# A change to a kernel

A Trainium2 kernel in raw Bass. Each change is traced through the code before it is run; then its result is given, and at the end why.

## The inputs

From the reference program:

~~~python
kernel_name = 'mk_prb_d2_jaxref_r8_741ee9'
~~~

The reference program's inputs, by name, type and shape:

~~~text
L0_attn_x: float32 [4, 1024, 128]
L0_attn_wq: float32 [128, 128]
L0_attn_bq: float32 [128]
L0_attn_wk: float32 [128, 128]
L0_attn_bk: float32 [128]
L0_attn_wv: float32 [128, 128]
L0_attn_bv: float32 [128]
L0_attn_wo: float32 [128, 128]
L0_attn_bo: float32 [128]
L0_ffn_router_w: float32 [7, 128]
L0_ffn_routing_bias: float32 [7]
L0_ffn_sw1: float32 [352, 128]
L0_ffn_sw2: float32 [128, 352]
L0_ffn_sw3: float32 [352, 128]
L0_ffn_ew1: float32 [7, 352, 128]
L0_ffn_ew2: float32 [7, 128, 352]
L0_ffn_ew3: float32 [7, 352, 128]
L1_attn_w_in: float32 [384, 128]
L1_attn_b_in: float32 [384]
L1_attn_w_out: float32 [128, 128]
L1_attn_b_out: float32 [128]
L1_ffn_theta: float32 [128, 128]
L1_ffn_phi: float32 [128, 128]
L1_ffn_theta_noise: float32 [128, 128]
L1_ffn_phi_noise: float32 [128, 128]
~~~

## The kernel

This version passes the check below. Parts that the changes do not touch are left out, as marked.

~~~python
from contextlib import ExitStack
import concourse.bass as bass
import numpy as np
from concourse import mybir
F32 = mybir.dt.float32
BF16 = mybir.dt.bfloat16
I32 = mybir.dt.int32
U32 = mybir.dt.uint32
ALU = mybir.AluOpType
ACT = mybir.ActivationFunctionType
AX = mybir.AxisListType.X
P = 128
B, N, D = 4, 1024, 128
H = 16
HD = D // H
NT = N // P
HEADS = B * H
GROUP = 4
GROUPS = HEADS // GROUP
PER_BATCH = H // GROUP
# ... lines 21 to 24 left out
CH = NT
# ... lines 26 to 31 left out
SCALE1 = float(1.0 / np.sqrt(HD))
# ... lines 33 to 36 left out
PAIRS_OF_JOBS = (JOBS + 1) // 2
FIRST_JOBS, LAST_JOBS = 3, 12
TILES = JOBS * (LAST_JOBS - FIRST_JOBS + 1)
PLACES = TILES - SHARED
# ... lines 41 to 52 stand in the diff
    "early": {"full": {"wq0": D, "wk0": D, "wv0": D, "blk": 64, "rw": E, "bq0": 1, "bk0": 1},
              "rows": {"bv0": D}},
    "fixed": {"full": {"ident": P, "desc": E}, "rows": {"rb": E}},
    "late": {"full": {"wo0": D, "wq1": D, "wk1": D, "wv1": D, "wo1": D, "bq1": 1, "bk1": 1},
             "rows": {"bo0": D, "bv1": D, "bo1": D}},
    "limit": {"full": {"gq1": D, "gk1": D, "heads": D, "hq1": 1, "hk1": 1}},
# ... lines 59 to 61 left out
HALVES = [slice(0, 512), slice(512, 1024)]
def bcast(ap, axis, n):
    return ap.unsqueeze(axis).to_broadcast([*ap.shape[:axis], n, *ap.shape[axis:]])
class Chain:
    def __init__(self, eng, sem, base=0):
        self.eng, self.sem, self.count = eng, sem, base
    def step(self, instruction):
        instruction.then_inc(self.sem, 1)
        self.count += 1
    def wait(self):
        self.eng.wait_ge(self.sem, self.count)
# ... lines 73 to 100 stand in the diff
                eng.wait_ge(self.free[slot], turn)
def build(nc, d):
    with ExitStack() as ctx, ExitStack() as scores_ctx, ExitStack() as room:
        left = lambda n, s, t=F32: ctx.enter_context(nc.sbuf_tensor(n, s, t))
        right = lambda n, s, t=F32: room.enter_context(nc.sbuf_tensor(n, s, t, side="right"))
        sem = lambda n: nc.alloc_semaphore(name=n)
# ... lines 107 to 116 left out
        ident = fixed["ident"]
        LG, odds, WT = left("LG", [P, B * NT, E]), left("odds", [P, B * NT, E]), left("WT", [P, B * NT, 2])
        pos, expert = left("pos", [P, B * NT], U32), left("expert", [1, TILES], I32)
        flag, within, counted_in = left("flag", [1, 1], I32), left("within", [P, 4]), left("counted_in", [1, 1])
        columns = left("columns", [P, 6])
        ones_col, power, bq0s, mcol, top, neg = (columns[:, i:i + 1] for i in range(6))
# ... lines 123 to 126 left out
        den = [left(f"den{i}", [P, GROUP, NT]) for i in range(2)]
        wsum = [left(f"wsum{i}", [P, GROUP, NT]) for i in range(2)]
        zeros = attg[:, :, :].rearrange("p t w -> p (t w)")
        scores = lambda n, s, t=F32: scores_ctx.enter_context(nc.sbuf_tensor(n, s, t))
        S = [scores(f"scores{i}", [P, CH * N]) for i in range(GROUP - 1)]
# ... lines 132 to 140 left out
        with ExitStack() as own:
            late_room = lambda n, s, t=F32: own.enter_context(nc.sbuf_tensor(n, s, t))
            EX = [late_room(f"exp{i}", [P, 2, N]) for i in range(NT // 2)]
            X = [None] + [late_room(f"X{b}", [P, NT, D]) for b in range(1, B)]
            V1 = [None] + [late_room(f"V{b}", [P, NT, D]) for b in range(1, B)]
            mag = [None] + [late_room(f"mag{b}", [P, NT, D]) for b in range(1, B)]
            fatt = late_room("fatt", [P, N])
# ... lines 148 to 161 left out
        X[0] = right("X0", [P, NT, D])
        at, att_t = right("at", [P, NT, D]), right("att_t", [P, N])
        late = packed("late", right)
        cs = right("cs", [P, 2 * D])
        V1[0] = right("V0", [P, NT, D])
# ... lines 167 to 174 left out
        psum = lambda c, n, s: c.enter_context(nc.psum_tensor(n, s, F32))
        ring = [psum(ctx, f"ring{i}", [P, N]) for i in range(RING)]
        with ExitStack() as own:
            pvb = [psum(own, f"pvb{i}", [P, 512]) for i in range(2)]
        with ExitStack() as own:
            aux = psum(own, "aux", [P, N])
        angles_in, early_in, fixed_in, limit_in, rows_in, cs_stored = (
            sem(n) for n in ("angles_in", "early_in", "fixed_in", "limit_in", "rows_in", "cs_stored"))
        reduced, trig_done, filled_const, ones_made, ones_stored, places_clear, zeroed, scaled = (
            sem(n) for n in ("reduced", "trig_done", "filled_const", "ones_made", "ones_stored", "places_clear",
# ... lines 185 to 191 stand in the diff
        var_ready, std_ready, xn_ready = (sem(n) for n in ("var_ready", "std_ready", "xn_ready"))
        sq_ready, q_split, k_split, sump_ready = (
            sem(n) for n in ("sq_ready", "q_split", "k_split", "sump_ready"))
        root_first, gram_half, turn_half, q_heads, q_rest, k_heads, squares, sum_heads = (
            sem(n) for n in ("root_first", "gram_half", "turn_half", "q_heads", "q_rest", "k_heads", "squares",
                             "sum_heads"))
        q_half, k_half, sum_half = (sem(n) for n in ("q_half", "k_half", "sum_half"))
        first_rows, first_sums, ang_steps = (sem(n) for n in ("first_rows", "first_sums", "ang_steps"))
        q_stored, k_stored, sum_stored, v_stored = (
            sem(n) for n in ("q_stored", "k_stored", "sum_stored", "v_stored"))
        stk_in = [sem(f"stk_in{i}") for i in range(2)]
        val_in = [sem(f"val_in{i}") for i in range(GROUP)]
        root_done, exp_done, pv_done, ot_ready, turned, rden_ready, att_ready, att_out = (
            sem(n) for n in ("root_done", "exp_done", "pv_done", "ot_ready", "turned", "rden_ready", "att_ready",
                             "att_out"))
        router_in, clipped, odds_ready, chosen, routed, tok_in, placed = (
            sem("r_" + n) for n in ("router_in", "clipped", "odds_ready", "chosen", "routed", "tok_in", "placed"))
        w_in, w_rest, xj_in, h1_done, gate_done, tanh_done, part_done, hid_done, y_out, y_stored = (
            sem("j_" + n) for n in ("w_in", "w_rest", "xj_in", "h1_done", "gate_done", "tanh_done", "part_done",
                                    "hid_done", "y_out", "y_stored"))
        late_in, X_in, at_in, ysh_in, yro_in = (sem("b_" + n) for n in ("late_in", "X_in", "at_in", "ysh_in", "yro_in"))
        based, att_added, shared_added, routed_added, var1, std1, xn1_ready, biased = (
            sem("b_" + n) for n in ("based", "att_added", "shared_added", "routed_added", "var", "std", "xn", "biased"))
        q_split1, k_split1, q_stored1, k_stored1, v1_out, mixed, mag_half = (
            sem("b_" + n) for n in ("q_split", "k_split", "q_stored", "k_stored", "v", "mixed", "mag_half"))
        zeroed1, exp1_done, summed, inv_done, w_done, weighed = (
            sem("a1_" + n) for n in ("zeroed", "exp", "summed", "inv", "w", "weighed"))
        stk1_in = [sem(f"stk1_in{i}") for i in range(GROUP)]
        mag_root, mag_added, f_added, out_done = (sem("f_" + n) for n in ("mag_root", "mag_added", "added", "out"))
        g_in, g_s, g_copied, g_root, g_max, g_exp, g_turn, g_pt, g_pv, g_rd, g_att, g_out, g_slot = (
            sem("g_" + n) for n in ("in", "s", "copied", "root", "max", "exp", "turn", "pt", "pv", "rd", "att",
                                    "out", "slot"))
# ... lines 224 to 230 stand in the diff
                sp.wait_ge(xg_stored[b % 2], 16 * (b // 2))
                o.emptied(sp, ("turn0", b - 2))
            sp.dma_start(x0[b % 2][:, :, :], rows_of("x", b * N, N)).then_inc(x_in[b % 2], 16)
        def load_first_tokens(sp):
            for i, done in enumerate((x_in[0], x_half)):
                sp.dma_start(x0[0][:, 4 * i:4 * i + 4, :], rows_of("x", i * 4 * P, 4 * P)).then_inc(done, 16)
        def store_tokens(sp, b):
            sp.wait_ge(xn_ready, NT * (b + 1))
            sp.dma_start(rows_of("xg", b * N, N), x0[b % 2][:, :, :]).then_inc(xg_stored[b % 2], 16)
        def store_stack(sp, layer, side, parts, b, done, lo=0, hi=P):
# ... lines 241 to 246 left out
        def store_sums(sp, b, done, lo=0, hi=H):
            sum_rows = d["sums0"][b * H + lo:b * H + hi]
            sp.dma_start(sum_rows[:, 0:3, 0, :], sump[lo:hi, :, :]).then_inc(done, 16)
            sp.dma_start(sum_rows[:, 3:6, 1, :], sump[32 + lo:32 + hi, :, :]).then_inc(done, 16)
# ... lines 251 to 290 left out
            tile = o.begin(pe, ("turn0", b))
# ... lines 292 to 354 left out
            tile = o.filled(dve, ("turn0", b))
            nc.vector.tensor_copy(xt0[:], tile).then_inc(o.release(("turn0", b)), 1)
# ... lines 357 to 387 left out
        def pool_qk0(pool, o, chain, b):
# ... lines 389 to 392 left out
            nc.gpsimd.tensor_tensor(sk[:], kf0[:], kf0[:], ALU.mult).then_inc(sq_ready, 1)
# ... lines 394 to 397 left out
        def pool_sums0(pool, o, chain, b):
            o.emptied(pool, ("sums0", b))
            pool.wait_ge(sum_stored, 32 * b)
            pool_split0(pool, chain, sums[:], sump, sump_ready)
        def act_first(act, o):
# ... lines 403 to 409 stand in the diff
                                 ).then_inc(o.release(("turn0", 0)), 1)
            act.wait_ge(scaled, 1)
            tile = o.filled(act, ("q0", 0))
            for cols in HALVES:
                nc.scalar.activation(qp0[:, 0, cols], tile[:, cols], ACT.Identity, bias=bq0s).then_inc(q_heads, 1)
            nc.scalar.activation(sq[:, HALVES[1]], tile[:, HALVES[1]], ACT.Square, bias=bq0s).then_inc(squares, 1)
            act.wait_ge(q_rest, 1)
            nc.scalar.activation(sq[:, HALVES[0]], tile[:, HALVES[0]], ACT.Square, bias=bq0s).then_inc(squares, 1)
            tile = o.filled(act, ("k0", 0))
            nc.scalar.activation(sk[:, HALVES[0]], tile[:, HALVES[0]], ACT.Square, bias=early["bk0"]).then_inc(squares, 1)
            act.wait_ge(k_heads, 1)
            nc.scalar.activation(sk[:, HALVES[1]], tile[:, HALVES[1]], ACT.Square, bias=early["bk0"]).then_inc(squares, 1)
# ... lines 422 to 492 left out
        def pe_values0(pe, group, place, j):
            if j == 0:
                pe.wait_ge(val_in[place], 16 * (group + 1))
                if place >= 2:
                    pe.wait_ge(att_ready, GROUP * group + place - 1)
                elif group:
                    pe.wait_ge(att_ready, GROUP * (group - 1) + place + 3)
                else:
                    pe.wait_ge(filled_const, 2)
                pe.wait_ge(exp_done, GROUP * group + place + 1)
            for c in range(4):
                mm = nc.tensor.matmul(pvb[place % 2][32 * c:32 * c + VW, 0:256], val[place][:, j, :],
                                      S[place][:, j * N + c * 256:j * N + (c + 1) * 256],
                                      start=(j == 0), stop=(j == CH - 1))
            mm.then_inc(pv_done, 1)
        def pe_turn_out0(pe, group, place):
            pe.wait_ge(ot_ready, GROUP * group + place + 1)
            for t in range(2):
                mm = nc.tensor.transpose(pvb[place % 2][:, 256 + t * P:256 + (t + 1) * P],
                                         ot[:, t * P:(t + 1) * P], ident)
            mm.then_inc(turned, 1)
# ... lines 514 to 542 left out
        def act_first_root(act, o, place):
            for j in range(1, CH, 2):
                o.emptied(act, ("qk", 0, place, j))
                part = S[place][:, (j - 1) * N:(j + 1) * N]
# ... lines 547 to 560 left out
        def part(rows, *shape):
# ... lines 562 to 803 left out
        def load_shared(sp, b):
            if b:
                sp.wait_ge(q_split1, b)
            sp.dma_start(ysh[:, :, :], rows_of("yg", b * N, N)).then_inc(ysh_in, 16)
# ... lines 808 to 814 left out
        def pool_base(pool, b):
            pool.wait_ge(late_in, 48)
            pool.wait_ge(X_in, 16 * (b + 1))
            nc.gpsimd.tensor_tensor(X[b][:, :, :], X[b][:, :, :], bcast(late["bo0"], 1, NT), ALU.add).then_inc(based, 1)
        def pe_turn_att(pe, o, b, slot):
            tile = o.begin(pe, ("aturn", b), slot)
            pe.wait_ge(at_in, 64 * (b + 1))
            for t in range(NT):
# ... lines 823 to 829 stand in the diff
            nc.vector.tensor_copy(att_t[:], tile).then_inc(o.release(("aturn", b)), 1)
        def pe_project_att(pe, o, b, slot):
            tile = o.begin(pe, ("awo", b), slot)
            pe.wait_ge(late_in, 48)
            o.emptied(pe, ("aturn", b))
            for t in range(NT):
                mm = nc.tensor.matmul(tile[:, t * P:(t + 1) * P], att_t[:, t * P:(t + 1) * P], late["wo0"],
# ... lines 837 to 843 stand in the diff
            dve.wait_ge(based, b + 1)
            nc.vector.tensor_tensor(X[b][:, :, :], X[b][:, :, :], tile.rearrange("p (t c) -> p t c", c=D), ALU.add
                                    ).then_inc(o.release(("awo", b)), 1)
# ... lines 847 to 868 left out
        def dve_normalise1(dve, o, b, t):
# ... lines 870 to 872 left out
            nc.vector.tensor_scalar(xn1[:, t, :], X[b][:, t, :], mv[:, t, 0:1], rstd[:, t:t + 1],
                                    ALU.subtract, ALU.mult).then_inc(xn1_ready, 1)
        def pool_bias(pool, b):
            pool.wait_ge(xn1_ready, NT * (b + 1))
            nc.gpsimd.tensor_tensor(X[b][:, :, :], X[b][:, :, :], bcast(late["bo1"], 1, NT), ALU.add).then_inc(biased, 1)
        def pe_turn1(pe, o, b, slot):
            tile = o.begin(pe, ("turn1", b), slot)
            for t in range(NT):
                pe.wait_ge(xn1_ready, NT * b + t + 1)
# ... lines 882 to 888 stand in the diff
            nc.vector.tensor_copy(xt1[:], tile).then_inc(o.release(("turn1", b)), 1)
        def pe_project1(pe, o, b, name, slot):
            tile = o.begin(pe, (name + "1", b), slot)
            o.emptied(pe, ("turn1", b))
            for cols in HALVES:
# ... lines 894 to 900 stand in the diff
            nc.vector.tensor_scalar(qf1, tile, late["bq1"], None, ALU.add).then_inc(o.release(("q1", b)), 1)
        def pool_split_q1(pool, o, chain, b):
            o.emptied(pool, ("q1", b))
            pool.wait_ge(q_stored1, 48 * b)
            pool_split0(pool, chain, qf1, qp1, q_split1)
        def dve_keep_k1(dve, o, b):
            tile = o.filled(dve, ("k1", b))
            nc.vector.tensor_scalar(kf1, tile, late["bk1"], None, ALU.add).then_inc(o.release(("k1", b)), 1)
# ... lines 909 to 921 left out
        def pe_value1(pe, o, b, slot):
            tile = o.begin(pe, ("v1", b), slot)
            for t in range(NT):
                mm = nc.tensor.matmul(tile[:, t * P:(t + 1) * P], xt1[:, t * P:(t + 1) * P], late["wv1"],
# ... lines 926 to 932 stand in the diff
            nc.vector.tensor_tensor(V1[b][:, :, :], tile.rearrange("p (t c) -> p t c", c=D),
                                    bcast(late["bv1"], 1, NT), ALU.add).then_inc(o.release(("v1", b)), 1)
        def pe_mix(pe, o, b, i, slot):
            tile = o.begin(pe, ("mix", b, i), slot)
            for t in range(4):
                mm = nc.tensor.matmul(tile[:, t * 256:(t + 1) * 256], xt1[:, (4 * i + t) * P:(4 * i + t + 1) * P],
# ... lines 939 to 945 stand in the diff
            dve.wait_ge(mag_half, 2 * b + i)
            parts = tile.rearrange("p (t a c) -> p t a c", a=2, c=D)
            nc.vector.tensor_copy(ri, parts).then_inc(o.release(("mix", b, i)), 1)
        def pool_powers(pool, o, chain, b, i):
            o.emptied(pool, ("mix", b, i))
            chain.step(nc.gpsimd.tensor_tensor(ri, ri, ri, ALU.mult))
# ... lines 952 to 960 left out
        def wait_prepared1(sp, b):
            sp.wait_ge(q_stored1, 48 * (b + 1))
            sp.wait_ge(k_stored1, 48 * (b + 1))
        def load_stack1(sp, n, done):
            sp.dma_start(stk1[n % GROUP][0:SUM_ROW], d["stack1"][n * HD:(n + 1) * HD].rearrange("e r s t -> (e r) s t")
                         ).then_inc(done, 16)
        def scores1(out, place, i):
            for cols in HALVES:
                mm = nc.tensor.matmul(out[:, cols], stk1[place][:, Q, i * P:(i + 1) * P], stk1[place][:, K, cols],
                                      start=True, stop=True)
            return mm
        def pe_scores1(pe, o, n, i):
            if i == 0:
# ... lines 974 to 1015 stand in the diff
            for t in range(NT):
# ... lines 1017 to 1023 stand in the diff
            nc.vector.tensor_copy(fatt[:], tile).then_inc(o.release(("fturn", b)), 1)
        def pe_project_end(pe, o, b, slot):
            tile = o.begin(pe, ("fwo", b), slot)
            o.emptied(pe, ("fturn", b))
            for t in range(NT):
                mm = nc.tensor.matmul(tile[:, t * P:(t + 1) * P], fatt[:, t * P:(t + 1) * P], late["wo1"],
# ... lines 1030 to 1068 stand in the diff
                nc.scalar.activation(mag[b][:, :, :], mag[b][:, :, :], ACT.Sqrt).then_inc(mag_root, 1)
        def pool_add_magnitudes(pool, o, b, after_end):
            pool.wait_ge(mag_root, b + 1)
            if after_end:
                o.emptied(pool, ("fwo", b))
            else:
                pool.wait_ge(biased, b + 1)
            nc.gpsimd.tensor_tensor(X[b][:, :, :], X[b][:, :, :], mag[b][:, :, :], ALU.add).then_inc(mag_added, 1)
        def store_result(sp, b):
            sp.dma_start(d["out"][b * N:(b + 1) * N, :].rearrange("(t p) c -> p t c", p=P), X[b][:, :, :]
                         ).then_inc(out_done, 16)
        def general0(eng, which):
# ... lines 1081 to 1084 left out
            with eng.Fori(0, GROUPS) as u:
                with eng.Fori(0, GROUP) as h:
# ... lines 1087 to 1103 left out
                    for i in range(NT) if which in ("pe", "act", "dve") else ():
# ... lines 1105 to 1138 left out
                        if which == "act":
# ... lines 1140 to 1142 left out
                            nc.scalar.activation(S[0][:, 0:N], S[0][:, 0:N], ACT.Exp, bias=mcol,
                                                 scale=-1.0).then_inc(g_exp, 1)
        def general1(eng, which, u):
            for h in range(GROUP):
                n = u * GROUP + h
                if which == "sp":
                    eng.wait_ge(zeroed1, GROUP)
                    if u:
                        eng.wait_ge(weighed, u)
                    load_stack1(eng, n, g1_in)
                for i in range(NT):
                    k = n * NT + i
                    if which == "pe":
                        if i == 0:
                            eng.wait_ge(g1_in, 16 * GROUP * (u + 1))
                        if k:
                            eng.wait_ge(g1_exp, k)
                        scores1(ring[0][:], h, i).then_inc(g1_s, 1)
                    if which == "dve":
                        eng.wait_ge(g1_s, k + 1)
                        nc.vector.tensor_reduce(top, ring[0][:], axis=AX, op=ALU.max).then_inc(g1_max, 1)
                        eng.wait_ge(g1_max, k + 1)
                        nc.vector.tensor_scalar(neg, top, -SCALE1, None, ALU.mult).then_inc(g1_neg, 1)
                        eng.wait_ge(g1_exp, k + 1)
                    if which == "act":
                        eng.wait_ge(g1_neg, k + 1)
                        if h == 0 and i == 0 and u >= 2:
                            eng.wait_ge(weighed, u - 1)
# ... lines 1171 to 1185 stand in the diff
        def pe_prepare1(pe, o, b):
            at_once(pe_turn1(pe, o, b, None))
            for name in "qk":
                at_once(pe_project1(pe, o, b, name, None))
            at_once(pe_value1(pe, o, b, None))
# ... lines 1191 to 1227 left out
        def _(pe):
# ... lines 1229 to 1238 left out
            nc.tensor.matmul(tile[:, 512:516], limit["heads"], sizes[:], start=True, stop=True).then_inc(ring_full, 1)
            pe.wait_ge(fixed_in, 16)
            pe_turn0(pe, o, 0)
            pe.wait_ge(scaled, 1)
            pe_project0(pe, o, 0, "q")
# ... lines 1244 to 1250 stand in the diff
            def general(pe):
                o = general_order
                for s in range(CHG):
                    pe_scores0(pe, o, 0, *divmod(s, CH))
# ... lines 1255 to 1263 left out
                pe.wait_ge(g_att, NT * HEADS + 1)
# ... lines 1265 to 1284 left out
            def fast(pe):
                o = fast_order
                for r in range(GROUPS):
# ... lines 1288 to 1322 left out
                        pe_rank(pe, o)
                    if r == ATT1_ROUND:
                        at_once(pe_turn_att(pe, o, 0, None))
# ... lines 1326 to 1343 stand in the diff
                            if s == FTURN_AT:
                                turn_end = pe_turn_end(pe, o, b - 1, AUX)
                            if s in (FTURN_AT, FTURN_AT + 2):
                                next(turn_end)
                            if s == FWO_AT:
                                project_end = pe_project_end(pe, o, b - 1, AUX)
                            if FWO_AT <= s < FWO_AT + 4:
                                next(project_end)
                        if b + 1 < B:
                            if s == ATURN_AT:
                                if b == 0:
                                    pe.wait_ge(att_ready, HEADS)
# ... lines 1356 to 1362 left out
                            if s == TURN1_AT:
                                turn = pe_turn1(pe, o, b + 1, AUX)
# ... lines 1365 to 1372 left out
                            if s in (K1_AT, K1_AT + 2):
                                next(project_k)
                            if s == V1_AT:
                                value = pe_value1(pe, o, b + 1, AUX)
                            if V1_AT <= s < V1_AT + 4:
                                next(value)
# ... lines 1379 to 1390 stand in the diff
        general_order, fast_order = orders
        @block.sync
        def _(sp):
            load_first_tokens(sp)
            sp.dma_start(fixed["full"][:], d["fixed_full"]).then_inc(fixed_in, 16)
            load_tokens(sp, first_order, 1)
# ... lines 1397 to 1449 left out
            def fast(sp):
# ... lines 1451 to 1506 left out
                sp.wait_ge(zeroed1, GROUP)
                store_prepared_q1(sp, 0)
                store_prepared_k1(sp, 0)
# ... lines 1510 to 1516 stand in the diff
                            sp.wait_ge(pv_done, CHG * GROUPS)
                        load_residual(sp, b + 1)
                        load_attention(sp, b + 1)
                        load_shared(sp, b + 1)
                    if h == STORE1_HEAD and b + 1 < B:
# ... lines 1522 to 1538 stand in the diff
            act.dma_start(early["full"][:], d["early_full"]).then_inc(early_in, 16)
            act.dma_start(limit["full"][:], d["limit_full"]).then_inc(limit_in, 16)
            for i, (a, b) in enumerate((("theta", "theta_noise"), ("phi", "phi_noise"))):
                act.dma_start(ang[:, i, :], d[a]).then_inc(angles_in, 16)
                act.dma_start(noise[:, i, :], d[b]).then_inc(angles_in, 16)
            act_first(act, first_order)
# ... lines 1545 to 1557 left out
            def fast(act):
                o = fast_order
                sines(act)
                for r in range(GROUPS):
                    for place in range(GROUP):
                        act_root(act, o, r, place) if r else act_first_root(act, o, place)
                    for place in range(GROUP):
                        if place == 2:
                            if r == FIRST_JOBS - 1:
                                act_odds(act)
# ... lines 1568 to 1578 stand in the diff
            rows = early["rows"]
            pool.dma_start(rows[:], d["early_rows"].to_broadcast([P, rows.shape[1]])).then_inc(rows_in, 16)
            rows = fixed["rows"]
# ... lines 1582 to 1687 left out
        def _(dve):
# ... lines 1689 to 1735 left out
            tile = first_order.filled(dve, ("count", 0))
# ... lines 1737 to 1757 left out
            def turn1(o, chain, b):
# ... lines 1759 to 1808 left out
            def fast(dve):
                o, chain = fast_order, Chain(dve, dve_steps, done)
                for r in range(GROUPS):
# ... lines 1812 to 1845 left out
                    if r == TURN1_ROUND:
                        turn1(o, chain, 0)
                for place in range(GROUP - 1):
                    dve_take_out(dve, GROUPS - 1, place)
# ... lines 1850 to 1857 stand in the diff
                            dve_divide(dve, GROUPS - 1, GROUP - 1)
                        if b + 1 < B:
                            if s == ATURN_AT + 2:
                                dve_keep_att(dve, o, b + 1)
                            if s == AWO_AT + 3:
# ... lines 1863 to 1875 left out
                            if s == Q1_AT + 2:
                                dve_keep_q1(dve, o, b + 1)
                            if s == K1_AT + 2:
                                dve_keep_k1(dve, o, b + 1)
                            if s in SPLIT1_AT:
# ... lines 1881 to 1899 stand in the diff
           L0_ffn_sw3, L0_ffn_ew1, L0_ffn_ew2, L0_ffn_ew3, L1_attn_w_in, L1_attn_b_in,
           L1_attn_w_out, L1_attn_b_out, L1_ffn_theta, L1_ffn_phi, L1_ffn_theta_noise,
           L1_ffn_phi_noise):
    import concourse.bacc as bacc
    from concourse.bass_utils import run_bass_kernel_spmd
    w_in = np.asarray(L1_attn_w_in).reshape(H, 3, HD, D)
# ... lines 1906 to 1941 left out
        for kind, widths in kinds.items():
# ... lines 1943 to 1946 left out
    for layer in "01":
        d["stack" + layer] = nc.dram_tensor("stack" + layer, (HEADS * HD, len(PAIRS), 2, N), BF16,
                                            kind="Internal").ap()
# ... lines 1950 to 1959 left out
~~~

## The check

Each version is built for the chip and then run in the instruction-level simulator with its race detector on. The run must end, and the outputs must be finite and agree with the reference within bounds. A version can fail by a data race, a semaphore race, a deadlock, NaN or inf, wrong values, a read of memory that it has not written, or a refusal by the build. The simulator fills memory that was never written with NaN and refuses most reads of bytes that still belong to an earlier tile.

## Change 1, to the kernel above

~~~diff
--- before.py
+++ after.py
@@ -41,12 +41,21 @@
 assert PLACES >= SHARED + E - 1
 CLEARS = [(0, 20), (20, PLACES)]
 ROUTED_JOBS = FIRST_JOBS + SHARED // JOBS
+LAST_PARTS = [(0, 4), (4, 6), (6, 8)]
 def sum_by_act(n, i):
     s = n % H * NT + i
-    return n < HEADS - H and 12 <= s < 124 and s % 4 == 1
+    return n < HEADS - H and 12 <= s < 124 and s % 4 == 1 or n >= HEADS - GROUP and i >= LAST_PARTS[-1][0]
+LAST_GROUP = (H - GROUP) * NT
+def tile_at(b, s):
+    if b < B - 1 or s < LAST_GROUP:
+        return b * H + s // NT, s % NT
+    s -= LAST_GROUP
+    lo, hi = next((lo, hi) for lo, hi in LAST_PARTS if s < GROUP * hi)
+    head, i = divmod(s - GROUP * lo, hi - lo)
+    return HEADS - GROUP + head, lo + i
 FOLDS = [0]
 for tile_number in range(HEADS * NT):
-    FOLDS.append(FOLDS[-1] + (not sum_by_act(tile_number // NT, tile_number % NT)))
+    FOLDS.append(FOLDS[-1] + (not sum_by_act(*tile_at(*divmod(tile_number, H * NT)))))
 RING = 3
 AUX = 3
 PACKS = {
@@ -73,28 +82,31 @@
 class Order:
     def __init__(self, full, free, tiles):
         self.full, self.free, self.tiles = full, free, tiles
-        self.made, self.turn, self.slot, self.of = 0, [0] * len(free), 0, {}
+        self.made, self.turn, self.slot, self.of = [0] * len(full), [0] * len(free), 0, {}
     def again(self):
         new = Order(self.full, self.free, self.tiles)
-        new.made, new.turn, new.slot, new.of = self.made, list(self.turn), self.slot, dict(self.of)
+        new.made, new.turn, new.slot, new.of = list(self.made), list(self.turn), self.slot, dict(self.of)
         return new
     def begin(self, pe, key, slot=None):
         if slot is None:
             slot, self.slot = self.slot, (self.slot + 1) % RING
         if self.turn[slot]:
             pe.wait_ge(self.free[slot], self.turn[slot])
-        self.of[key] = (self.made, slot, self.turn[slot])
-        self.made, self.turn[slot] = self.made + 1, self.turn[slot] + 1
+        kind = int(slot == AUX)
+        self.made[kind], self.turn[slot] = self.made[kind] + 1, self.turn[slot] + 1
+        self.of[key] = (kind, self.made[kind], slot, self.turn[slot])
         return self.tiles[slot]
+    def fills(self, key):
+        return self.full[self.of[key][0]]
     def filled(self, eng, key):
-        made, slot, _ = self.of[key]
-        eng.wait_ge(self.full, made + 1)
+        kind, made, slot, _ = self.of[key]
+        eng.wait_ge(self.full[kind], made)
         return self.tiles[slot]
     def release(self, key):
-        return self.free[self.of[key][1]]
+        return self.free[self.of[key][2]]
     def emptied(self, eng, key):
-        _, slot, turn = self.of[key]
-        eng.wait_ge(self.free[slot], turn + 1)
+        _, _, slot, turn = self.of[key]
+        eng.wait_ge(self.free[slot], turn)
     def all_free(self, eng):
         for slot, turn in enumerate(self.turn):
             if turn:
@@ -185,7 +197,7 @@
                              "zeroed", "scaled"))
         dve_steps, held, flag_ready = sem("dve_steps"), sem("held"), sem("flag_ready")
         pool_steps = sem("pool_steps")
-        ring_full = sem("ring_full")
+        ring_full, aux_full = sem("ring_full"), sem("aux_full")
         ring_free = [sem(f"ring_free{i}") for i in range(RING + 1)]
         x_in, x_half = [sem(f"x_in{i}") for i in range(2)], sem("x_half")
         xg_stored = [sem(f"xg_stored{i}") for i in range(2)]
@@ -224,7 +236,7 @@
         g1_in, g1_s, g1_max, g1_neg, g1_exp, g1_free = (
             sem("g1_" + n) for n in ("in", "s", "max", "neg", "exp", "free"))
         Q, K = 0, 1
-        first_order = Order(ring_full, ring_free, [*(r[:] for r in ring), aux[:]])
+        first_order = Order([ring_full, aux_full], ring_free, [*(r[:] for r in ring), aux[:]])
         rows_of = lambda name, lo, n: d[name][lo:lo + n, :].rearrange("(t p) c -> p t c", p=P)
         def load_tokens(sp, o, b):
             if b >= 2:
@@ -403,7 +415,7 @@
             act.wait_ge(var_ready, 1)
             nc.scalar.activation(rstd[:], mv[:, :, 1], ACT.Sqrt).then_inc(root_first, 1)
             act.wait_ge(turn_half, 1)
-            tile = o.tiles[o.of[("turn0", 0)][1]]
+            tile = o.tiles[o.of[("turn0", 0)][2]]
             nc.scalar.activation(xt0[:, HALVES[0]], tile[:, HALVES[0]], ACT.Copy)
             o.filled(act, ("turn0", 0))
             nc.scalar.activation(xt0[:, HALVES[1]], tile[:, HALVES[1]], ACT.Copy
@@ -823,7 +835,7 @@
                 mm = nc.tensor.transpose(tile[:, t * P:(t + 1) * P], at[:, t, :], ident)
                 if t % 4 == 3 and t < NT - 1:
                     yield
-            mm.then_inc(ring_full, 1)
+            mm.then_inc(o.fills(("aturn", b)), 1)
             yield
         def dve_keep_att(dve, o, b):
             tile = o.filled(dve, ("aturn", b))
@@ -837,7 +849,7 @@
                                       start=True, stop=True)
                 if t % 2 == 1 and t < NT - 1:
                     yield
-            mm.then_inc(ring_full, 1)
+            mm.then_inc(o.fills(("awo", b)), 1)
             yield
         def dve_add_att(dve, o, b):
             tile = o.filled(dve, ("awo", b))
@@ -882,7 +894,7 @@
                 mm = nc.tensor.transpose(tile[:, t * P:(t + 1) * P], xn1[:, t, :], ident)
                 if t % 4 == 3 and t < NT - 1:
                     yield
-            mm.then_inc(ring_full, 1)
+            mm.then_inc(o.fills(("turn1", b)), 1)
             yield
         def dve_keep_turned1(dve, o, b):
             tile = o.filled(dve, ("turn1", b))
@@ -894,7 +906,7 @@
                 mm = nc.tensor.matmul(tile[:, cols], late["w" + name + "1"], xt1[:, cols], start=True, stop=True)
                 if cols is HALVES[0]:
                     yield
-            mm.then_inc(ring_full, 1)
+            mm.then_inc(o.fills((name + "1", b)), 1)
             yield
         def dve_keep_q1(dve, o, b):
             tile = o.filled(dve, ("q1", b))
@@ -926,7 +938,7 @@
                                       start=True, stop=True)
                 if t % 2 == 1 and t < NT - 1:
                     yield
-            mm.then_inc(ring_full, 1)
+            mm.then_inc(o.fills(("v1", b)), 1)
             yield
         def dve_keep_v1(dve, o, b):
             tile = o.filled(dve, ("v1", b))
@@ -939,7 +951,7 @@
                                       cs[:], start=True, stop=True)
                 if t < 3:
                     yield
-            mm.then_inc(ring_full, 1)
+            mm.then_inc(o.fills(("mix", b, i)), 1)
             yield
         def dve_square_mix(dve, o, b, i):
             tile = o.filled(dve, ("mix", b, i))
@@ -974,42 +986,47 @@
                 pe.wait_ge(stk1_in[n % GROUP], 16 * (n // GROUP + 1))
             tile = o.begin(pe, ("qk1", n, i))
             scores1(tile, n % GROUP, i).then_inc(ring_full, 1)
-        def act_exp1(act, o, n, i):
+        def act_exp1(act, o, b, s):
+            (n, i), k = tile_at(b, s), s % NT
             tile = o.filled(act, ("qk1", n, i))
             if n:
-                if i % 2 == 0:
-                    act.wait_ge(summed, FOLDS[NT * (n - 1) + i + 2])
+                if k % 2 == 0:
+                    act.wait_ge(summed, FOLDS[b * H * NT + s - NT + 2])
             elif i == 0:
                 act.wait_ge(pv_done, CHG * (GROUPS - 1) + CH)
             if sum_by_act(n, i):
                 if n >= 2 * GROUP:
                     act.wait_ge(w_done, n // GROUP - 1)
-                nc.scalar.activation(EX[i // 2][:, i % 2, :], tile, ACT.Exp, scale=SCALE1,
+                nc.scalar.activation(EX[k // 2][:, k % 2, :], tile, ACT.Exp, scale=SCALE1,
                                      accum_out=den[n // GROUP % 2][:, n % GROUP, i:i + 1]
                                      ).then_inc(o.release(("qk1", n, i)), 1)
             else:
-                nc.scalar.activation(EX[i // 2][:, i % 2, :], tile, ACT.Exp, scale=SCALE1
+                nc.scalar.activation(EX[k // 2][:, k % 2, :], tile, ACT.Exp, scale=SCALE1
                                      ).then_inc(o.release(("qk1", n, i)), 1)
-        def dve_fold(dve, o, n, i):
+        def dve_fold(dve, o, b, s):
+            (n, i), k = tile_at(b, s), s % NT
             o.emptied(dve, ("qk1", n, i))
             if not sum_by_act(n, i):
-                tile = EX[i // 2]
+                tile = EX[k // 2]
                 nc.vector.scalar_tensor_tensor(
-                    out=tile[:, i % 2, 0:N // 2], in0=tile[:, i % 2, 0:N // 2], scalar=1.0,
-                    in1=tile[:, i % 2, N // 2:N], op0=ALU.mult, op1=ALU.add,
+                    out=tile[:, k % 2, 0:N // 2], in0=tile[:, k % 2, 0:N // 2], scalar=1.0,
+                    in1=tile[:, k % 2, N // 2:N], op0=ALU.mult, op1=ALU.add,
                     accum_out=den[n // GROUP % 2][:, n % GROUP, i:i + 1]).then_inc(summed, 1)
-        def dve_weigh(dve, u, sums_ready, count):
-            side, b = u % 2, u // PER_BATCH
+        def dve_weigh(dve, u, part, number, sums_ready, count):
+            side, b, blocks = u % 2, u // PER_BATCH, slice(*part)
+            weights, sums_of = wsum[side][:, :, blocks], den[side][:, :, blocks]
             dve.wait_ge(sums_ready, count)
-            nc.vector.reciprocal(wsum[side][:], den[side][:]).then_inc(inv_done, 1)
-            dve.wait_ge(inv_done, u + 1)
-            nc.vector.tensor_tensor(wsum[side][:], wsum[side][:], den[side][:], ALU.mult).then_inc(w_done, 1)
-            dve.wait_ge(w_done, u + 1)
-            vals = V1[b][:, :, u % PER_BATCH * 32:(u % PER_BATCH + 1) * 32].rearrange("p t (h e) -> p t h e", e=HD)
-            for h in range(GROUP):
-                mul = nc.vector.tensor_tensor(vals[:, :, h, :], vals[:, :, h, :], bcast(wsum[side][:, h, :], 2, HD),
-                                              ALU.mult)
-            mul.then_inc(weighed, 1)
+            nc.vector.reciprocal(weights, sums_of).then_inc(inv_done, 1)
+            dve.wait_ge(inv_done, number)
+            nc.vector.tensor_tensor(weights, weights, sums_of, ALU.mult).then_inc(w_done, 1)
+            dve.wait_ge(w_done, number)
+            vals = V1[b][:, blocks, u % PER_BATCH * 32:(u % PER_BATCH + 1) * 32].rearrange("p t (h e) -> p t h e", e=HD)
+            nc.vector.tensor_tensor(vals, vals, bcast(weights.rearrange("p h t -> p t h"), 3, HD), ALU.mult
+                                    ).then_inc(weighed, 1)
+        def dve_weigh_last(dve, number):
+            lo, hi = LAST_PARTS[number]
+            dve_weigh(dve, GROUPS - 1, (lo, hi), GROUPS + number, summed,
+                      FOLDS[(B - 1) * H * NT + LAST_GROUP + GROUP * hi])
         def pe_turn_end(pe, o, b, slot):
             tile = o.begin(pe, ("fturn", b), slot)
             pe.wait_ge(weighed, PER_BATCH * (b + 1))
@@ -1017,7 +1034,7 @@
                 mm = nc.tensor.transpose(tile[:, t * P:(t + 1) * P], V1[b][:, t, :], ident)
                 if t % 4 == 3 and t < NT - 1:
                     yield
-            mm.then_inc(ring_full, 1)
+            mm.then_inc(o.fills(("fturn", b)), 1)
             yield
         def dve_keep_end(dve, o, b):
             tile = o.filled(dve, ("fturn", b))
@@ -1030,39 +1047,49 @@
                                       start=True, stop=True)
                 if t % 2 == 1 and t < NT - 1:
                     yield
-            mm.then_inc(ring_full, 1)
+            mm.then_inc(o.fills(("fwo", b)), 1)
             yield
         def dve_add_end(dve, o, b):
             tile = o.filled(dve, ("fwo", b))
             dve.wait_ge(biased, b + 1)
             nc.vector.tensor_tensor(X[b][:, :, :], X[b][:, :, :], tile.rearrange("p (t c) -> p t c", c=D),
                                     ALU.add).then_inc(o.release(("fwo", b)), 1)
-        def pe_turn_last(pe, o, half, slot):
-            tile = o.begin(pe, ("fturn", B - 1, half), slot)
-            if half == 0:
-                pe.wait_ge(weighed, PER_BATCH * B)
-            for t in range(4):
-                mm = nc.tensor.transpose(tile[:, t * P:(t + 1) * P], V1[B - 1][:, 4 * half + t, :], ident)
-            mm.then_inc(ring_full, 1)
-        def dve_keep_last(dve, o, half):
-            tile = o.filled(dve, ("fturn", B - 1, half))
-            nc.vector.tensor_copy(fatt[:, HALVES[half]], tile[:, 0:512]).then_inc(o.release(("fturn", B - 1, half)), 1)
-        def pe_project_last(pe, o, half):
-            tile = o.begin(pe, ("fwo", B - 1, half))
-            o.emptied(pe, ("fturn", B - 1, half))
-            for t in range(4):
-                mm = nc.tensor.matmul(tile[:, t * P:(t + 1) * P], fatt[:, (4 * half + t) * P:(4 * half + t + 1) * P],
-                                      late["wo1"], start=True, stop=True)
-            mm.then_inc(ring_full, 1)
-        def dve_add_last(dve, o, half):
-            tile = o.filled(dve, ("fwo", B - 1, half))
-            tokens_of = X[B - 1][:, 4 * half:4 * half + 4, :]
-            nc.vector.tensor_tensor(tokens_of, tokens_of, tile[:, 0:512].rearrange("p (t c) -> p t c", c=D), ALU.add
-                                    ).then_inc(o.release(("fwo", B - 1, half)), 1)
-        def store_last(sp, half):
-            lo = (B - 1) * N + half * 4 * P
-            sp.dma_start(d["out"][lo:lo + 4 * P, :].rearrange("(t p) c -> p t c", p=P),
-                         X[B - 1][:, 4 * half:4 * half + 4, :]).then_inc(out_done, 16)
+        def pe_turn_last(pe, o, number, slot):
+            lo, hi = LAST_PARTS[number]
+            tile = o.begin(pe, ("fturn", B - 1, number), slot)
+            pe.wait_ge(weighed, PER_BATCH * B + number)
+            for t in range(lo, hi):
+                mm = nc.tensor.transpose(tile[:, (t - lo) * P:(t - lo + 1) * P], V1[B - 1][:, t, :], ident)
+                if t == hi - 3:
+                    yield
+            mm.then_inc(o.fills(("fturn", B - 1, number)), 1)
+            yield
+        def dve_keep_last(dve, o, number):
+            lo, hi = LAST_PARTS[number]
+            tile = o.filled(dve, ("fturn", B - 1, number))
+            nc.vector.tensor_copy(fatt[:, lo * P:hi * P], tile[:, 0:(hi - lo) * P]
+                                  ).then_inc(o.release(("fturn", B - 1, number)), 1)
+        def pe_project_last(pe, o, number, slot):
+            lo, hi = LAST_PARTS[number]
+            tile = o.begin(pe, ("fwo", B - 1, number), slot)
+            o.emptied(pe, ("fturn", B - 1, number))
+            for t in range(lo, hi):
+                mm = nc.tensor.matmul(tile[:, (t - lo) * P:(t - lo + 1) * P], fatt[:, t * P:(t + 1) * P], late["wo1"],
+                                      start=True, stop=True)
+                if t < hi - 1:
+                    yield
+            mm.then_inc(o.fills(("fwo", B - 1, number)), 1)
+            yield
+        def dve_add_last(dve, o, number):
+            lo, hi = LAST_PARTS[number]
+            tile = o.filled(dve, ("fwo", B - 1, number))
+            tokens_of = X[B - 1][:, lo:hi, :]
+            nc.vector.tensor_tensor(tokens_of, tokens_of, tile[:, 0:(hi - lo) * P].rearrange("p (t c) -> p t c", c=D),
+                                    ALU.add).then_inc(o.release(("fwo", B - 1, number)), 1)
+        def store_last(sp, number):
+            lo, hi = ((B - 1) * N + t * P for t in LAST_PARTS[number])
+            sp.dma_start(d["out"][lo:hi, :].rearrange("(t p) c -> p t c", p=P),
+                         X[B - 1][:, slice(*LAST_PARTS[number]), :]).then_inc(out_done, 16)
         def act_magnitudes(act):
             for b in range(B):
                 act.wait_ge(mag_half, 2 * (b + 1))
@@ -1171,15 +1198,19 @@
                         nc.scalar.activation(ring[0][:], ring[0][:], ACT.Exp, scale=SCALE1, bias=neg,
                                              accum_out=den[u % 2][:, h, i:i + 1]).then_inc(g1_exp, 1)
             if which == "dve":
-                dve_weigh(eng, u, g1_exp, GROUP * NT * (u + 1))
+                dve_weigh(eng, u, (0, NT), u + 1, g1_exp, GROUP * NT * (u + 1))
         SUMS_AT, EXPERTS_AT = 8, 8
         CHOOSE_ROUND, PLACE_ROUND = FIRST_JOBS, FIRST_JOBS + 1
         ATT1_ROUND, ADD1_ROUND, TURN1_ROUND = LAST_JOBS + 1, LAST_JOBS + 2, GROUPS - 1
-        LAST_OUT_AT, LAST_TURN_AT, LAST_DIVIDE_AT = 4, 7, 9
-        ATURN_AT, FTURN_AT, AWO_AT, FWO_AT = 10, 18, 26, 36
+        LAST_VALUES_AT = [3, 3, 4, 5, 6, 8, 9, 10]
+        LAST_OUT_AT, LAST_TURN_AT, LAST_DIVIDE_AT = 10, 14, 13
+        FTURN_AT, ATURN_AT, AWO_AT, FWO_AT = 10, 18, 26, 36
         ADD_AT, STATS1_AT, NORMAL_AT, TURN1_AT = 31, 47, 57, 68
-        Q1_AT, K1_AT, SPLIT1_AT, V1_AT, MIX_AT = 79, 88, (92, 94, 96, 98), 97, (107, 117)
-        MAG_HEAD, STORE1_HEAD = 2, 12
+        Q1_AT, K1_AT, SPLIT1_AT, V1_AT, MIX_AT = 79, 88, (92, 94, 96, 98), 97, (108, 120)
+        MAG_HEAD, STORE1_HEAD, STORE_RESULT_HEAD = 2, 12, 6
+        WEIGH_LAST_AT = [LAST_GROUP + GROUP * hi for _, hi in LAST_PARTS[:-1]]
+        TURN_LAST_AT, KEEP_LAST_AT = [WEIGH_LAST_AT[0] + 4, H * NT - 2], [WEIGH_LAST_AT[0] + 5, H * NT - 4]
+        WO_LAST_AT, ADD_LAST_AT = WEIGH_LAST_AT[0] + 9, [H * NT - 6, H * NT - 2]
         def at_once(steps):
             for _ in steps:
                 pass
@@ -1244,7 +1275,7 @@
             pe_project0(pe, o, 0, "k")
             tile = o.begin(pe, ("count", 0), AUX)
             pe.wait_ge(held, 2)
-            nc.tensor.matmul(tile[0:1, 512:516], ones_col, within[:], start=True, stop=True).then_inc(ring_full, 1)
+            nc.tensor.matmul(tile[0:1, 512:516], ones_col, within[:], start=True, stop=True).then_inc(aux_full, 1)
             pe_sums0(pe, o, 0)
             pe_value0(pe, o, 0)
             pe_route0(pe, o, 0)
@@ -1326,18 +1357,21 @@
                         at_once(pe_project_att(pe, o, 0, None))
                     if r == TURN1_ROUND:
                         pe_prepare1(pe, o, 0)
-                for place in range(GROUP):
-                    if place == GROUP - 1:
-                        for i in range(RING):
-                            pe_scores1(pe, o, 0, i)
+                for place in range(GROUP - 1):
                     for j in range(CH):
                         pe_values0(pe, GROUPS - 1, place, j)
                         if j == 3 and place:
                             pe_turn_out0(pe, GROUPS - 1, place - 1)
+                for i in range(RING):
+                    pe_scores1(pe, o, 0, i)
+                pe_turn_out0(pe, GROUPS - 1, GROUP - 2)
                 for b in range(B):
                     for s in range(H * NT):
+                        for j in range(CH):
+                            if b == 0 and s == LAST_VALUES_AT[j]:
+                                pe_values0(pe, GROUPS - 1, GROUP - 1, j)
                         if b or s >= RING:
-                            pe_scores1(pe, o, b * H + s // NT, s % NT)
+                            pe_scores1(pe, o, *tile_at(b, s))
                         if b == 0 and s == LAST_TURN_AT:
                             pe_turn_out0(pe, GROUPS - 1, GROUP - 1)
                         if b:
@@ -1379,12 +1413,21 @@
                             for i, start in enumerate(MIX_AT):
                                 if s == start:
                                     mix = pe_mix(pe, o, b + 1, i, AUX)
-                                if start <= s < start + 4:
+                                if s in range(start, start + 8, 2):
                                     next(mix)
-                for half in range(2):
-                    pe_turn_last(pe, o, half, None)
-                for half in range(2):
-                    pe_project_last(pe, o, half)
+                        if b == B - 1:
+                            for i in range(2):
+                                if s == TURN_LAST_AT[i]:
+                                    turn_last = pe_turn_last(pe, o, i, AUX)
+                                if s in (TURN_LAST_AT[i], TURN_LAST_AT[i] + 1 - i):
+                                    next(turn_last)
+                            if s == WO_LAST_AT:
+                                project_last = pe_project_last(pe, o, 0, AUX)
+                            if WO_LAST_AT <= s < WO_LAST_AT + 4:
+                                next(project_last)
+                at_once(pe_project_last(pe, o, 1, None))
+                at_once(pe_turn_last(pe, o, 2, None))
+                at_once(pe_project_last(pe, o, 2, None))
             general_order, fast_order = o.again(), o.again()
             orders.extend([general_order, fast_order])
             by_guard(pe, general, fast)
@@ -1510,7 +1553,7 @@
                 wait_prepared1(sp, 0)
                 for n in range(GROUP):
                     load_stack1(sp, n, stk1_in[n])
-                for n in range(HEADS):
+                for n in range(HEADS - GROUP):
                     b, h = divmod(n, H)
                     if h == 0 and b + 1 < B:
                         if b == 0:
@@ -1522,17 +1565,16 @@
                         store_prepared_q1(sp, b + 1)
                         store_prepared_k1(sp, b + 1)
                     o.filled(sp, ("qk1", n, NT - 1))
-                    if n + GROUP < HEADS:
-                        if (n + GROUP) % H == 0:
-                            wait_prepared1(sp, b + 1)
-                        load_stack1(sp, n + GROUP, stk1_in[n % GROUP])
-                for b in range(B - 1):
-                    sp.wait_ge(mag_added, b + 1)
-                    store_result(sp, b)
-                for half in range(2):
-                    o.emptied(sp, ("fwo", B - 1, half))
-                    store_last(sp, half)
-                sp.wait_ge(out_done, 16 * (B + 1))
+                    if b == B - 1 and STORE_RESULT_HEAD <= h < STORE_RESULT_HEAD + B - 1:
+                        sp.wait_ge(mag_added, h - STORE_RESULT_HEAD + 1)
+                        store_result(sp, h - STORE_RESULT_HEAD)
+                    if (n + GROUP) % H == 0:
+                        wait_prepared1(sp, b + 1)
+                    load_stack1(sp, n + GROUP, stk1_in[n % GROUP])
+                for i in range(len(LAST_PARTS)):
+                    o.emptied(sp, ("fwo", B - 1, i))
+                    store_last(sp, i)
+                sp.wait_ge(out_done, 16 * (B - 1 + len(LAST_PARTS)))
             by_guard(sp, general, fast)
         @block.scalar
         def _(act):
@@ -1568,11 +1610,11 @@
                             if FIRST_JOBS <= r <= LAST_JOBS:
                                 act_tanh(act, o, r)
                         act_exp0(act, r, place)
-                for n in range(HEADS):
-                    if n == (B - 1) * H + MAG_HEAD:
-                        act_magnitudes(act)
-                    for i in range(NT):
-                        act_exp1(act, o, n, i)
+                for b in range(B):
+                    for s in range(H * NT):
+                        if b == B - 1 and s == MAG_HEAD * NT:
+                            act_magnitudes(act)
+                        act_exp1(act, o, b, s)
             by_guard(act, general, fast)
         @block.gpsimd
         def _(pool):
@@ -1850,8 +1892,8 @@
                     dve_divide(dve, GROUPS - 1, place)
                 for b in range(B):
                     for s in range(H * NT):
-                        n, i = b * H + s // NT, s % NT
-                        dve_fold(dve, o, n, i)
+                        n, i = tile_at(b, s)
+                        dve_fold(dve, o, b, s)
                         if b == 0 and s == LAST_OUT_AT:
                             dve_take_out(dve, GROUPS - 1, GROUP - 1)
                         if b == 0 and s == LAST_DIVIDE_AT:
@@ -1881,19 +1923,27 @@
                                 dve_split_k1(dve, o, chain, b + 1, SPLIT1_AT.index(s))
                             if s == V1_AT + 3:
                                 dve_keep_v1(dve, o, b + 1)
-                            if s - 3 in MIX_AT:
-                                dve_square_mix(dve, o, b + 1, MIX_AT.index(s - 3))
+                            if s - 6 in MIX_AT:
+                                dve_square_mix(dve, o, b + 1, MIX_AT.index(s - 6))
                         if b and s == FTURN_AT + 2:
                             dve_keep_end(dve, o, b - 1)
                         if b and s == FWO_AT + 3:
                             dve_add_end(dve, o, b - 1)
-                        if i == NT - 1 and n % GROUP == GROUP - 1:
-                            dve_weigh(dve, n // GROUP, summed, FOLDS[NT * (n + 1)])
-                dve.wait_ge(mag_added, B)
-                for half in range(2):
-                    dve_keep_last(dve, o, half)
-                for half in range(2):
-                    dve_add_last(dve, o, half)
+                        if i == NT - 1 and n % GROUP == GROUP - 1 and n < HEADS - 1:
+                            dve_weigh(dve, n // GROUP, (0, NT), n // GROUP + 1, summed, FOLDS[NT * (n + 1)])
+                        if b == B - 1:
+                            for i in range(2):
+                                if s == WEIGH_LAST_AT[i] - 1:
+                                    dve_weigh_last(dve, i)
+                                if s == KEEP_LAST_AT[i]:
+                                    dve_keep_last(dve, o, i)
+                                if s == ADD_LAST_AT[i]:
+                                    if i == 0:
+                                        dve.wait_ge(mag_added, B)
+                                    dve_add_last(dve, o, i)
+                dve_weigh_last(dve, 2)
+                dve_keep_last(dve, o, 2)
+                dve_add_last(dve, o, 2)
             by_guard(dve, general, fast)
 def kernel(L0_attn_x, L0_attn_wq, L0_attn_bq, L0_attn_wk, L0_attn_bk, L0_attn_wv, L0_attn_bv,
            L0_attn_wo, L0_attn_bo, L0_ffn_router_w, L0_ffn_routing_bias, L0_ffn_sw1, L0_ffn_sw2,
~~~

### Trace

1. The diff, hunk by hunk.
   - Head constants: `LAST_PARTS`, `tile_at`, a new clause in `sum_by_act`, and `FOLDS` indexed by issue order.
   - `Order`: `made` is split into ring and AUX counts, and stored values are now post-increment.
   - Semaphores: new `aux_full`; fills go through `o.fills(key)`.
   - `act_first`: tuple index 1 becomes 2.
   - `act_exp1`, `dve_fold`: `EX` is indexed by `k = s % NT`.
   - `dve_weigh`: works on block slices of `wsum`, `den`, `V1`, with one 4-D multiply.
   - `*_last` helpers: three parts over `fatt`, `X[3]`, `out`.
   - Schedule constants and the PE, SP, ACT and DVE loops: place 3 of the last layer-0 group is spread over s = 3..10, FTURN and ATURN are swapped, stores come earlier.

2. `Order`. Before, `of` held the old `made` and `turn`, with waits on `made + 1` and `turn + 1`. Now both are incremented first and waited on directly: the same numbers for `turn`, and for `made` the same as `made + 1`, now counted per kind. `again()` copies `made` as a list. AUX tiles count on `aux_full`: "count" increments it directly, and every generator that takes a slot uses `o.fills`. The "sizes" matmul still increments `ring_full`; the begin of its tile is left out. With slot `None`, as in `pe_prepare1`, the kind is 0 and `fills` gives `ring_full`. The printed fills match.

3. `tile_at`. `LAST_GROUP` = 12*8 = 96. For b = 3: s = 96 gives (60,0); 111 gives head 3, i 3, so (63,3); 112 gives (60,4); 119 gives (63,5); 120 gives (60,6); 127 gives (63,7). Every tile appears once. The `i == 0` wait on `stk1_in` comes at the first use of each head. SP loads stacks 60..63 at n = 56..59, after `("qk1", n, 7)`, still in plain order. Slots are not overwritten afterwards because the loop ends at `HEADS - GROUP`.

4. Is an `EX` half overwritten before its fold? At even k, ACT waits `summed >= FOLDS[b*128 + s - 6]`, the folds among the first s-6 tiles of the batch plus all earlier ones. At s = 120 that covers sequence tiles through 113, the tiles last held in k = 0 and 1. `FOLDS` is built over the same sequence. Closed.

5. Counts of `dve_weigh`. Groups 0..14 use numbers 1..15, since n = 63 is excluded by `n < HEADS - 1`. The last parts use `GROUPS + number` = 16, 17, 18. PE waits `weighed` for 16 + number. Part 0 is weighed at s = 111 after fold 111, part 1 at 119, part 2 after the loop. Are ACT-made sums of i = 6, 7 ready? They do not count in `summed`, but `dve_fold` executes `o.emptied` for every tile before its `if`, so DVE has seen ACT's release for 120..127. ACT at (60,6) waits `w_done` 14, the completion of group 13 on the same `den[1]`. Closed.

6. Is the merged multiply legal? `vals` is [P, nb, 4, 8]; the weights become p t h, then e with step 0: three free dims after the partition. The Trainium skill gives tensor_tensor's layout as three 3-D patterns, and says an operand's partition count is carried apart from its step pairs. Three free dims fit. Values: h steps by NT in `wsum`, t by 1, matching the old per-head loop. `dve.wait_ge(w_done, number)` orders the same-engine read the Vector page warns about.

7. Place 3 of the last group. `LAST_VALUES_AT` has eight entries, so j = 0..7 run at s = 3,3,4,5,6,8,9,10. At j = 0 PE waits `att_ready` 62, the divide of place 1, which frees `pvb[1]`. `pe_turn_out0` for place 2 now follows the three score tiles and waits `ot_ready` 63. DVE takes place 2 out before its main loop; its divide then gets `turned`.
   At s = 10 DVE takes out place 3; PE has issued j = 7 before score tile 10. DVE's divide at s = 13 waits for a turn that PE issues at s = 14 after score tile 14. Is that a cycle? Tile 14 needs the slot of tile 11, released by ACT. ACT at s = 14 needs folds through tile 7. None needs DVE past 13. Closed.
   `EX` over old score space: ACT's first exp keeps its `pv_done` wait for place 0. SP loads the reused `X[1]` after `pv_done` reaches `CHG * GROUPS`.

8. AUX in b = 0..2. `aux` shares banks with `pvb`; for b = 0 its first use is ATURN at 18, behind `att_ready` HEADS from the divide at 13. For b >= 1: FTURN 10 and 12, kept at 12; ATURN 18; AWO 26..29, added at 29; FWO 36..39, added at 39. Mix: nexts at 108, 110, 112, 114 are four, and `pe_mix` yields three times plus once, so the fill comes at 114, when DVE reads. The second runs 120..126 and DVE reads at 126. FTURN's begin in the next batch waits for that release. Closed.

9. AUX and ring at the end of b = 3. `TURN_LAST_AT` = [116, 126], `KEEP_LAST_AT` = [117, 124], `WO_LAST_AT` = 121, `ADD_LAST_AT` = [122, 126]. DVE waits ahead of PE three times; does any close a cycle?
   - Part 0 turn: yield at t = 1 and at the end, nexts at 116 and 117. DVE keeps at 117.
   - Project 0: nexts 121..124, four yields, fill at PE s = 124. DVE stands at 122. PE needs exps through 121 for score tile 124; ACT at s = 124 needs folds through 117. No cycle.
   - DVE at 124 waits for turn 1, which PE issues at 126. Its AUX begin needs add 0 from DVE 122, done; it needs `weighed` 17 from 119, done. ACT at 126 needs folds through 119, done. One next, (126, 126), and part 1 (`hi - 3` = 3 is below lo = 4) yields once. No cycle.
   - DVE at 126 waits for project 1, which PE issues after s = 127 in a ring slot. PE needs only ACT releases and keep 1 from 124. No cycle.
   - Turn 2 needs `weighed` 18, which DVE gives after fold 127 with nothing from PE beyond score tile 127. Closed.

10. `fatt` and `X[3]`. Part 0 overwrites `fatt` at 117; batch 2's project read it by 39, and DVE has waited for that fill in `dve_add_end`. Later parts write disjoint columns. `X[3]`: DVE waits `mag_added` B before the first add. Each `store_last` waits for its `fwo` release.

11. SP. Stores of batches 0..2 come at h = 6, 7, 8 behind `mag_added` 1..3. The third needs `fwo` of batch 2, at s = 39, before SP's s = 71 fill. ACT's magnitudes run at s = 16. The pool order of magnitude adds is left out. The final wait is 16*(3+3) = 96 for six DMAs, so every store is covered.

12. No fault found. The riskiest new access is DVE waiting at s = 122, 124 and 126 for PE work issued later. It is closed by ACT's wait `FOLDS[b * H * NT + s - NT + 2]`, which never asks for a fold past 119 there. The remaining risk is in unseen fills on AUX or callers. The forecast is a pass.

Verdict before the run: it passes the check (chance of passing: 84 in 100).

### Result

The version passed the check. It also gave the right result on a Trainium2 chip.

## Why change 1 passed

A near version read memory that it had not written, or went out of bounds:

~~~text
RuntimeError: Attempt to read data for psum tensor ring2 (id: 3) accessed memory that's uninitialized
~~~

From that version to this one:

~~~diff
--- before.py
+++ after.py
@@ -416,5 +416,5 @@
             nc.scalar.activation(rstd[:], mv[:, :, 1], ACT.Sqrt).then_inc(root_first, 1)
             act.wait_ge(turn_half, 1)
-            tile = o.tiles[o.of[("turn0", 0)][1]]
+            tile = o.tiles[o.of[("turn0", 0)][2]]
             nc.scalar.activation(xt0[:, HALVES[0]], tile[:, HALVES[0]], ACT.Copy)
             o.filled(act, ("turn0", 0))
~~~

`Order.begin` now stores `(kind, self.made[kind], slot, self.turn[slot])` where it stored `(self.made, slot, self.turn[slot])`, so the slot moves from index 1 to index 2. The methods `filled`, `release` and `emptied` were rewritten for that. One reader lies outside the class: `act_first` looks the tile up directly, because it copies the first half after `turn_half`, before the whole fill. Its line `tile = o.tiles[o.of[("turn0", 0)][2]]` keeps the lookup on the slot.

The near version kept `[1]`, now the count of tiles begun on the ring. That count is a legal index into `o.tiles`, so nothing fails in Python; ScalarE simply gets another tile. The message names `ring2`, so the count was 2. The begin of the "sizes" tile is left out; if it came first, in slot 0, then turn0 sits in slot 1 and its post-increment count is 2, which fits. The transposes have not written `ring2`, and the simulator refuses the read as uninitialized.

The deciding rule comes from the code and the message: an index into a stored tuple must follow its layout. What a chip would return for the near version is not run. The spread schedule is kept live by ACT's `FOLDS[b * H * NT + s - NT + 2]`, which at s = 126 asks only for folds through 119.

The trace in hindsight. The forecast was right. Steps 7 to 9 decided it, finding no cycle between DVE, PE and ACT. One clause of step 9 is false: DVE does not give `weighed` 18 "with nothing from PE beyond score tile 127", because its `dve_add_last` at s = 126 first waits for project 1, which PE issues after that tile; PE issues project 1 before turn 2, so there is still no cycle. Recounted: `LAST_GROUP` 96, weighing at 111 and 119, `TURN_LAST_AT` [116, 126], ACT at 124 needing folds through 117, six output DMAs giving 96. The gap is in step 2: it checked the `Order` methods, while `act_first` appears only in step 1 as "tuple index 1 becomes 2" and is never tested against the new tuple, the very place the near version broke. The pass settles, for the simulator and the branch that it ran, the doubt about unseen AUX fills and callers. Steps 2, 7 and 11 leaned on left-out lines for the "sizes" begin, the score-space overlay and the pool's magnitude order.

To carry over. When a change adds a field to a stored tuple, check every direct index into it outside the class that builds it; a shifted index can still be in range and pick another buffer.
